# A change to a kernel

A Trainium2 kernel in raw Bass. Each change is traced through the code before it is run; then its result is given, and at the end why.

## The inputs

From the reference program:

~~~python
kernel_name = 'mk_xattn_seq_d4_seqx_r8_2d69d7'
~~~

The reference program's inputs, by name, type and shape:

~~~text
x: float32 [4, 512, 128]
ctx_1024: float32 [4, 154, 128]
itok_BxS2_4_31999: int32 [4, 154]
ctxb_2048x64: float32 [4, 154, 64]
L0_xattn_A: float32 [64, 64]
L0_xattn_Bmat: float32 [128, 64]
L0_xattn_Cmat: float32 [64, 128]
L0_xattn_W_in: float32 [128, 128]
L0_xattn_b_in: float32 [128]
L0_xattn_W_qkv: float32 [384, 128]
L0_xattn_b_qkv: float32 [384]
L0_xattn_W_o: float32 [128, 128]
L0_xattn_b_o: float32 [128]
L0_xattn_W_prog: float32 [128, 64]
L0_xattn_b_prog: float32 [128]
L0_xattn_g1: float32 [128]
L0_xattn_beta1: float32 [128]
L0_xattn_g2: float32 [128]
L0_xattn_beta2: float32 [128]
L1_xattn_W_qkv: float32 [384, 128]
L1_xattn_b_qkv: float32 [384]
L1_xattn_W_o: float32 [128, 128]
L1_xattn_b_o: float32 [128]
L1_xattn_ln_gamma: float32 [128]
L1_xattn_ln_beta: float32 [128]
L2_xattn_ln1_g: float32 [128]
L2_xattn_ln1_b: float32 [128]
L2_xattn_w_qkv: float32 [384, 128]
L2_xattn_w_prj1: float32 [128, 128]
L2_xattn_b_prj1: float32 [128]
L2_xattn_ln2_g: float32 [128]
L2_xattn_ln2_b: float32 [128]
L2_xattn_w_q: float32 [128, 128]
L2_xattn_w_kv: float32 [256, 128]
L2_xattn_w_prj2: float32 [128, 128]
L2_xattn_b_prj2: float32 [128]
L2_xattn_ln3_g: float32 [128]
L2_xattn_ln3_b: float32 [128]
L2_xattn_w_fc1: float32 [512, 128]
L2_xattn_b_fc1: float32 [512]
L2_xattn_w_fc2: float32 [128, 512]
L2_xattn_b_fc2: float32 [128]
L3_xattn_ln_g: float32 [128]
L3_xattn_ln_b: float32 [128]
L3_xattn_wq: float32 [128, 1024]
L3_xattn_bq: float32 [1024]
L3_xattn_wkv: float32 [128, 2048]
L3_xattn_bkv: float32 [2048]
L3_xattn_wo: float32 [1024, 128]
L3_xattn_bo: float32 [128]
~~~

## The kernel

This version passes the check below. Parts that the changes do not touch are left out, as marked.

~~~python
from contextlib import ExitStack
import numpy as np
import concourse.bass as bass
from concourse import mybir
F32 = mybir.dt.float32
BF16 = mybir.dt.bfloat16
ACT = mybir.ActivationFunctionType
ALU = mybir.AluOpType
AXX = mybir.AxisListType.X
B, T, D = 4, 512, 128
KV, KP = 154, 160
KL = KV - 128
C = 128
NCH = T // C
TOK = B * C
S = 64
HID = 512
EPS = 1e-5
HS3 = 64
E3 = 1024
BIG = -1.0e38
QPART = (0, 0, 0, 1, 1, 2)
KPART = (0, 1, 2, 0, 1, 0)
NCOMBO = len(QPART)
TURN_EARLY = 5
NAHEAD = 2
class Layer:
    def __init__(self, name, heads, hd, own_keys=False, causal=False):
        self.name, self.heads, self.hd = name, heads, hd
        self.own_keys, self.causal = own_keys, causal
        self.packs = heads // 4
        self.wide = hd == HS3
        self.per_tile = 1 if hd == 16 else 2
    def leftover(self, c):
        return not self.own_keys and not (self.causal and c == 0)
    def units(self, c):
        out = [("left", 0, 0)] if self.leftover(c) else []
        blocks = range(c + 1) if self.own_keys else range(1)
        return out + [("full", p, k) for p in range(self.packs) for k in blocks]
    def max_banks(self, c):
        n = self.keys(c)
        per = min(512 // n, self.heads)
        return [(h, min(per, self.heads - h)) for h in range(0, self.heads, per)]
    def keys(self, c):
        if self.own_keys:
            return (c + 1) * C
        return KV if self.leftover(c) else C
    def masked_block(self, c):
        if not self.causal:
            return None
        if self.own_keys:
            return c
        return 0 if c == 0 else None
    def masked_left(self, c):
        return self.causal and not self.own_keys and c == 1
L0 = Layer("L0", 8, 16)
L1 = Layer("L1", 16, 8)
L2S = Layer("L2S", 16, 8, own_keys=True, causal=True)
L2X = Layer("L2X", 16, 8)
L3 = Layer("L3", 16, HS3, causal=True)
ORDER = [L0, L1, L2S, L2X, L3]
SPLIT_ON_VECTOR = (L0, L1)
PARAMS = [
    [("L1bq", 1), ("L0g1", 1), ("L0be1", 1), ("L0bq", 1), ("L0bk", 1),
     ("L0bv", 1), ("L0wq", 128), ("L0wk", 128), ("L0wv", 128), ("L0wo", 128), ("L0bo", 128),
     ("L0g2", 1), ("L0be2", 1), ("L0win", 128), ("L0bin", 1), ("L0bmat", S), ("L0at", S),
     ("L0cp", 128), ("L0bprog", 128)],
    [("ctxT", B * KP), ("L1bk", 1), ("L1bv", 1), ("L1wq", 128), ("L1wk", 128), ("L1wv", 128),
     ("L1wo", 128), ("L1bo", 128), ("L1g", 128), ("L1b", 128),
     ("L2g1", 1), ("L2b1", 1), ("L2g2", 1), ("L2b2", 1), ("L2g3", 1), ("L2b3", 1),
     ("L2Swq", 128), ("L2Swk", 128), ("L2Swv", 128), ("L2Swo", 128), ("L2Sbo", 128),
     ("L2Xwq", 128), ("L2Xwk", 128), ("L2Xwv", 128), ("L2Xwo", 128), ("L2Xbo", 128),
     ("fc1", HID), ("bfc1", HID // 128), ("fc2", HID), ("bfc2", 128)],
    [("L3g", 1), ("L3b", 1), ("L3wq", E3), ("L3bq", E3 // 128), ("L3wk", E3), ("L3bk", E3 // 128),
     ("L3wv", E3), ("L3bv", E3 // 128), ("L3wo", E3), ("L3bo", 128)],
    [("ident", 128)],
]
EARLY = [("ctx", B * D), ("ctxl", B * D), ("probs", B * KV)]
CONSTS = [("identb", 128), ("maxsel", 16 * 128), ("leftsel", 4 * 128), ("mask", 128), ("maskT", 128), ("maskLT", 128)]
def columns(group):
    at, out = 0, {}
    for name, n in group:
        out[name] = (at, n)
        at += n
    return out, at
class Step:
    def __init__(self, kind, args, g0, g1, mx, u, f, l, o, nm, sp, ld, ln, xd, fi, op):
        self.kind, self.args = kind, args
        self.g0, self.g1, self.mx, self.u, self.f, self.l, self.o = g0, g1, mx, u, f, l, o
        self.nm, self.sp, self.ld, self.ln, self.xd, self.fi, self.op = nm, sp, ld, ln, xd, fi, op
def make_plan():
    count = dict.fromkeys("g0 g1 mx u f l o nm sp ld ln xd fi op".split(), 0)
    plan = []
    ended = {}
    closed = [0]
    needs = {}
    fill_no = {}
    todo, urgent = [], []
    def add(kind, *args, **events):
        plan.append(Step(kind, args, **count))
        for k, n in events.items():
            count[k] += n
    def later(kind, *args, **events):
        return lambda: add(kind, *args, **events)
    def split(layer, what, i, fill):
        add("split", layer, what, i, fill_no[fill], sp=1, ld=layer.per_tile * NCOMBO)
    def norm(what, c):
        return [later("ln", what, c), later("norm", what, c, ln=1)]
    def turn(what, c):
        add("turn", what, c, g0=1)
        needs["turned"] = count["g0"]
    def project(layer, what, i, fill):
        add("project", layer, what, needs["turned"], g1=1)
        split(layer, what, i, fill)
        needs["stack", i] = count["ld"]
    def own_values(i, c):
        add("own_values", c, fill_no["own keys"], needs["turned"], g0=1)
        needs["values", i] = count["g0"]
    def front(i):
        layer, c = instances[i]
        out = [] if layer is L1 else norm("x", c)
        if layer is L2S:
            out = [out[0], None, out[1], None]
        out.append(lambda: turn(layer, c))
        if layer is not L3:
            out.append(lambda: project(layer, "q", i, "start"))
        if layer.own_keys:
            out += [lambda: project(layer, "k", i, "own keys"), lambda: own_values(i, c)]
        return out
    def project3(c, b):
        def half(h):
            add("project3", c, b, h, needs["turned"], g1=1)
            needs["queries", c, b] = count["g1"]
        return [lambda: half(0), lambda: half(1)]
    def key_prep(layer, fill):
        def keys():
            add("keys", layer, g1=2)
            split(layer, "k", 0, fill)
            needs["keys", layer.name] = count["ld"]
        return [keys]
    def value_prep(layer, fill):
        def values():
            add("values", layer, fill_no[fill], g0=2)
            needs["values", layer.name] = count["g0"]
        return [values]
    def keys3(t, half):
        add("keys3", t, half, fill_no["layer 3"], g1=1)
        needs["keys", L3.name] = count["g1"]
    def values3(b, part):
        add("values3", b, part, fill_no["layer 3"], g0=1)
        needs["values", L3.name] = count["g0"]
    def fill(name, pieces=1):
        def piece(k):
            add("fill", name, k, pieces, fi=int(k == pieces - 1))
            fill_no[name] = count["fi"]
        return [lambda k=k: piece(k) for k in range(pieces)]
    def mlp(c):
        return norm("x", c) + [lambda: turn("mlp", c), lambda: add("mlp1", c, needs["turned"], g0=2, g1=2), later("mlp2", c, g0=1, xd=1)]
    def back(layer, c):
        out = [later("back", layer, c, g0=1, xd=1)]
        if layer is L0:
            out += norm("x", c) + [lambda: turn("u", c), lambda: add("u1", needs["turned"], g1=1), later("u2", c, g0=1)]
        if layer is L1:
            out += norm("x", c) + [later("affine", c, xd=1)]
        if layer is L2X:
            out += mlp(c)
        return out
    def maxima(batch, at, n):
        i, layer, c, b = batch
        n_banks = len(layer.max_banks(c))
        for m in range(n_banks * at // n, n_banks * (at + 1) // n):
            if layer.wide:
                loads, g1 = 0, max(needs["queries", c, b], needs["keys", L3.name])
            else:
                loads, g1 = max(needs["stack", i], 0 if layer.own_keys else needs["keys", layer.name]), 0
            add("max", layer, i, c, b, m, loads, g1, mx=1)
    def negmax(batch):
        add("negmax", batch[1], batch[3], nm=1)
    def negmaxT(batch):
        add("negmaxT", *batch, g1=1)
        needs["negmax", batch[0], batch[3]] = count["g1"]
    def is_ahead(batch):
        return batch[1] is L1 and batch[2] < NAHEAD
    def attend(batch, unit, scored):
        i, layer, c, b = batch
        if unit[0] == "left":
            return
        _, p, k = unit
        last_block = k == (c if layer.own_keys else 0)
        last_pack = p == layer.packs - 1
        closes = last_block and (layer.wide or last_pack)
        opens = k == 0 and (layer.wide or p == 0)
        values = needs["values", i if layer.own_keys else layer.name]
        add("attend", layer, c, b, p, k, scored, opens, last_block, values, o=int(closes))
        if closes:
            closed[0] = scored.f + 1
        if layer.wide:
            add("weigh3", c, b, p, closed[0])
            if p % 2:
                urgent.append(later("turn3", b, p // 2, count["o"], g0=1))
            if last_pack:
                urgent.append(later("out3", c, b, g0=1, xd=1))
    def run(first, end, tasks):
        batches = [(i, *instances[i], b) for i in range(first, end) for b in range(B)]
        if not is_ahead(batches[0]):
            maxima(batches[0], 0, 1)
            negmax(batches[0])
            negmaxT(batches[0])
        held = before = None
        for n, batch in enumerate(batches):
            i, layer, c, b = batch
            following = batches[n + 1] if n + 1 < len(batches) and not is_ahead(batches[n + 1]) else None
            todo.extend(tasks(i, b))
            units = layer.units(c)
            n_units = len(units)
            spread = max(1, n_units - 2)
            turned = needs["negmax", i, b]
            for k, unit in enumerate(units):
                turn_now = following and k == n_units - 1
                if turn_now and n_units > TURN_EARLY:
                    negmaxT(following)
                add("score", layer, i, c, b, unit, turned, u=1, f=int(unit[0] == "full"), l=int(unit[0] == "left"))
                scored = plan[-1]
                if turn_now and n_units <= TURN_EARLY:
                    negmaxT(following)
                if urgent:
                    urgent.pop(0)()
                if held is not None:
                    attend(*held)
                held = (batch, unit, scored)
                if following and k < spread:
                    maxima(following, k, spread)
                    if k == spread - 1:
                        negmax(following)
                if k == 0 and before and not before[1].wide:
                    add("attended0", before[1], closed[0])
                if before and not before[1].wide:
                    if k == 1:
                        add("attended1", before[1], before[3], g0=1)
                    if k == 2:
                        add("attended2", before[1], before[3], g1=1)
                        if before[3] == B - 1:
                            first, *rest = back(before[1], before[2])
                            urgent.append(first)
                            todo.extend(rest)
                slots = (B - b) * n_units - k
                held_up = (b == 0 and k == 0) or (urgent and not layer.wide)
                for _ in range(0 if held_up else min(len(todo), max(1, -(-len(todo) // slots)))):
                    step = todo.pop(0)
                    if step:
                        step()
            if b == B - 1:
                ended[i] = count["f"]
            before = batch
        attend(*held)
        i, layer, c, b = before
        if layer.wide:
            while urgent:
                urgent.pop(0)()
        else:
            add("attended0", layer, closed[0])
            add("attended1", layer, b, g0=1)
            add("attended2", layer, b, g1=1)
            todo.extend(back(layer, c))
    def flush():
        while todo:
            step = todo.pop(0)
            if step:
                step()
    instances = [(layer, c) for layer in ORDER for c in range(NCH)]
    at = {layer.name: NCH * n for n, layer in enumerate(ORDER)}
    keys_first, queries_second, the_rest = fill("start", 3)
    todo += [keys_first] + norm("ctx", 0) + [queries_second, later("ctx_turn", 0, g0=1)]
    todo += norm("ctxl", 0) + [later("ctx_turn", 1, g0=1), the_rest, later("biases"), later("operand", L0, op=1)]
    to_stats, *to_operands = front(0)
    todo += [to_stats] + key_prep(L0, "start") + to_operands + value_prep(L0, "start")
    flush()
    def tasks0(i, b):
        probs = [later("probs")] if i == 0 and b == 1 else []
        return front(i + 1) if b == 0 and i + 1 < NCH else probs
    run(0, NCH, tasks0)
    todo += fill("layer 1") + key_prep(L1, "layer 1") + value_prep(L1, "layer 1")
    for c in range(NCH):
        if c:
            todo.append(later("states", c - 1))
            todo.append(later("state_out", c - 1, g0=1, xd=1))
        if 0 < c <= NAHEAD:
            i = at["L1"] + c - 1
            todo.append(None)
            for step in front(i):
                todo += [step, None]
            todo += [None] * 8
            for b in range(B):
                batch = (i, L1, c - 1, b)
                banks = len(L1.max_banks(c - 1))
                todo += [lambda batch=batch, m=m, n=banks: maxima(batch, m, n) for m in range(banks)]
                todo += [lambda batch=batch: negmax(batch), None, lambda batch=batch: negmaxT(batch)]
        steps = range(max(1, c * C), (c + 1) * C)
        n_tasks, done = len(todo), 0
        for t in steps:
            add("scan", t)
            while done < n_tasks * (t - steps[0] + 1) // len(steps):
                step = todo.pop(0)
                done += 1
                if step:
                    step()
    add("states", NCH - 1)
    todo.append(later("state_out", NCH - 1, g0=1, xd=1))
    flush()
    steps3 = [lambda t=t, half=half: keys3(t, half) for t in range(8) for half in range(2)] + \
        [lambda b=b, part=part: values3(b, part) for b in range(B) for part in range(3)]
    def tasks1(i, b):
        layer, c = instances[i]
        if i + 1 == at["L3"]:
            return front(i + 1) if b == B - 2 else steps3[(c - 1)::NCH - 1] if b == 0 else []
        if b > 0:
            return []
        out = [] if layer is L1 and c + 1 < NAHEAD else front(i + 1)
        if layer is L1 and c == 0:
            out += [later("late_params")]
        if layer is L1 and c == NAHEAD:
            out = fill("own keys", 6) + out
        if layer is L2S and c == 1:
            out += key_prep(L2X, "layer 1") + value_prep(L2X, "layer 1")
        if layer is L2X and c == 0:
            out += fill("layer 3", 6) + [later("operand", L3, op=1)]
        if layer is L2X and c > 0:
            for n, step in enumerate(steps3[(c - 1)::NCH - 1]):
                out.insert(min(2 * n + 1, len(out)), step)
        return out
    run(at["L1"], at["L3"], tasks1)
    to_back, *last_mlp = todo
    urgent += project3(0, 0) + [to_back] + project3(0, 1)
# ... lines 334 to 336 left out
    def tasks3(i, b):
        c = instances[i][1]
        if c == 0:
            if b < 2:
                return project3(0, b + 2) + (front(i + 1) if b == 1 else [])
            return project3(1, 0) if b == 2 else project3(1, 1) + project3(1, 2)
        out = project3(c, B - 1) if b == 0 else []
        if c == 1 and b == 0:
            out += last_mlp
        if c + 1 < NCH:
            out += front(i + 1) if b == 0 else project3(c + 1, b - 1)
        return out
# ... lines 349 to 351 left out
def build(nc, x_dram, early_dram, params_dram, consts_dram, out_dram):
    plan, total, ended = make_plan()
    ctx = ExitStack()
    def sb(name, shape, dt=F32):
        return ctx.enter_context(nc.sbuf_tensor(name, shape, dt))
    def sem(name):
        return ctx.enter_context(nc.semaphore(name))
    with ctx:
# ... lines 360 to 364 left out
        def P(name):
            for (at, _), t in zip(places, par):
                if name in at:
                    o, n = at[name]
                    return t[:, o:o + n]
            raise KeyError(name)
        def K(name):
            o, n = const_at[name]
            return con[:, o:o + n]
        X = sb("residual", [128, NCH, B, D])
        Z = sb("normed", [128, B, D])
        XT = sb("normedT", [128, TOK])
        QF = sb("projected", [128, B * KP])
        SPL = sb("parts", [128, 3, B * KP], BF16)
        QS = sb("query_stack", [128, 2, 8, TOK], BF16)
        Q3 = QS[:, :, :, :].rearrange("p a g n -> p (a g n)").bitcast(F32).rearrange("p (g n) -> p g n", g=8)
        KAW = sb("key_stack", [128, 16 * B * KP // 2])
        KA = KAW[:, :].bitcast(BF16).rearrange("p (h n) -> p h n", h=16)
        ARENA = sb("own_key_stack", [128, 16 * B * T // 2 + 64])
        KS = ARENA[:, 0:16 * B * T // 2].bitcast(BF16).rearrange("p (c h n) -> p c h n", c=NCH, h=16)
        K3 = ARENA[:, 0:16 * B * KP].rearrange("p (h n) -> p h n", h=16)
        V3L = ARENA[:, 16 * B * KP:16 * (B * KP + 260)].rearrange("p (b k n) -> p b k n", b=B, k=4)
        HT = ARENA[:, 16 * (B * KP + 260):16 * (B * KP + 260) + 4 * TOK].rearrange("p (j n) -> p j n", j=4)
        UT = ARENA[:, 0:T * B].rearrange("p (t b) -> p t b", b=B)
        ZT = ARENA[:, T * B:2 * T * B].rearrange("p (t b) -> p t b", b=B)
        SS = ARENA[:, 2 * T * B:3 * T * B].rearrange("p (b t) -> p b t", b=B)
        early_at, n_early = columns(EARLY)
        EA = ARENA[:, 3 * T * B:3 * T * B + n_early]
        def early(name):
            o, n = early_at[name]
            return EA[:, o:o + n].rearrange("p (b n) -> p b n", b=B)
        VW = sb("values", [128, B * 16 * 16 + B * 4 * 128])
        VA = VW[:, 0:B * 16 * 16].rearrange("p (b h n) -> p b h n", b=B, h=16)
        VAL = VW[:, B * 16 * 16:].rearrange("p (b k n) -> p b k n", b=B, k=4)
        CTX3 = VW[:, 0:E3]
        C3T = VW[:, E3:2 * E3].rearrange("p (t n) -> p t n", t=8)
        VAR = sb("values_arena", [128, B * 16 * 65])
        V0 = VAR[:, 0:B * 8 * 32].rearrange("p (b h n) -> p b h n", b=B, h=8)
        V0L = VAR[:, B * 8 * 32:2 * B * 8 * 32].rearrange("p (b k n) -> p b k n", b=B, k=2)
        VS = VAR[:, 0:B * NCH * 256].rearrange("p (b c h n) -> p b c h n", b=B, c=NCH, h=16)
        V3 = VAR[:, 0:B * 16 * 65].rearrange("p (b h n) -> p b h n", b=B, h=16)
        ZC = sb("normed_ctx", [128, B, KP])
        CT0, CT3 = VAR[:, 2 * B * 256:2 * B * 256 + B * KP].rearrange("p (b n) -> p b n", b=B), ZC
        PR = sb("probs", [128, 3, 512])
        PL = sb("probs_left", [128, 2, 512])
        OS = sb("attended", [128, 2, 512])
        CTK = sb("attended_tok", [128, 2, D])
        CXT = sb("attendedT", [128, TOK])
        NMX = sb("negmax", [128, 2, 16])
        NMR = sb("negmax_rest", [128, 16])
        NM3 = sb("negmax_parts", [128, 2, 128], BF16)
        NMTA = VAR[:, 3072:3072 + NAHEAD * B * C // 2].bitcast(BF16).rearrange("p (k n) -> p k n", n=C)
        NMT = sb("negmaxT", [128, 2, 128], BF16)
        REC = sb("reciprocals", [128, 16])
        ST = sb("stats", [128, B, 6])
        MV = sb("mean_var", [128, B, 2])
        RS = sb("rstd", [128, 3, B])
        PM = sb("probs_sum", [128, B])
        SB = sb("scaled_bias", [128, 16])
        parts_dram = nc.dram_tensor("parts_dram", [3, 128, B * KP], BF16).ap()
        banks = [ctx.enter_context(nc.psum_tensor(f"bank{i}", [128, 512], F32)) for i in range(8)]
# ... lines 426 to 437 left out
        split_ready, operand_ready, fills, x_done = sem("split_ready"), sem("operand_ready"), sem("fills"), sem("x_done")
        bias_ready = sem("scaled_bias_ready")
        au_ready, silu_ready, y_ready, states_ready = sem("au_ready"), sem("silu_ready"), sem("y_ready"), sem("states_ready")
        def wait(eng, s, n):
            if n > 0:
                eng.wait_ge(s, n)
        def group(name):
            return next(i for i, (at, _) in enumerate(places) if name in at)
        def last_use(layer):
            return {L0: 0, L1: ended.get(NCH - 1), L2X: ended.get(2 * NCH - 1)}[layer]
        def q_op(layer, i, h, b):
            t = h // layer.per_tile
            src = Q3[:, h // 2, :] if layer.wide else QS[:, i % 2, t, :]
            return src[:, b * C:(b + 1) * C]
        def k_op(layer, h, b, lo, n):
            if layer.wide:
                return K3[:, h, b * KP + lo:b * KP + lo + n]
            if layer.own_keys:
                return KS[:, lo // C:(lo + n) // C, h, b * C:(b + 1) * C]
            return KA[:, h, b * KP + lo:b * KP + lo + n]
        def splits_on_vector(layer):
            return layer in SPLIT_ON_VECTOR
        def negmax_turned(layer, c, b):
            return NMTA[:, c * B + b, :] if layer is L1 and c < NAHEAD else NMT[:, b % 2, :]
        def v_ops(layer):
            return {L0: (V0, V0L), L1: (VA, VAL), L2X: (VA, VAL), L3: (V3, V3L)}[layer]
        block = ctx.enter_context(nc.Block())
        @block.sync
        def _(sp):
            def load_x(c):
                sp.dma_start(X[:, c, :, :], x_dram[:, c * C:(c + 1) * C, :].rearrange("b t f -> t b f")).then_inc(x_in[c], 16)
# ... lines 469 to 519 left out
        def _(pool):
            steps = [0]
            def link(ins):
                steps[0] += 1
                ins.then_inc(pool_step, 1)
                pool.wait_ge(pool_step, steps[0])
            def put(out, value):
                link(nc.gpsimd.memset(out, value))
            def last_put(out, value, n):
                nc.gpsimd.memset(out, value).then_inc(fills, 1)
                pool.wait_ge(fills, n)
            def ones_left(t, at, width, stride):
                return [t[32 * j:32 * j + KL, :, :, j * stride + at:j * stride + at + width] for j in range(4)]
            for st in plan:
                if st.kind == "fill":
# ... lines 535 to 549 left out
                    elif name == "layer 1":
# ... lines 551 to 557 left out
                        last_put(last, 1.0, n)
                    elif name == "own keys":
                        if piece == 0:
                            pool.wait_ge(g0_full, st.g0)
# ... lines 562 to 595 left out
        def _(pe):
            def mm(out, lhsT, rhs, start=True, stop=True):
                return nc.tensor.matmul(out, lhsT, rhs, start=start, stop=stop, skip_group_check=True)
            def parameters(name):
                pe.wait_ge(par_in[group(name)], 16)
            def operand(layer):
                return P("ctxT").rearrange("p (b n) -> p b n", b=B) if layer in (L1, L2X) else CT0
            parameters("ident")
            for st in plan:
# ... lines 605 to 612 left out
                elif k == "turn":
# ... lines 614 to 618 left out
                    for b in range(B):
                        src = X[:, c, b, :] if what is L1 else Z[:, b, :]
                        ins = nc.tensor.transpose(G0[:, b * C:(b + 1) * C], src, P("ident"))
                    ins.then_inc(g0_full, 1)
                elif k == "project":
                    layer, what, turned = st.args
                    pe.wait_ge(g0_free, turned)
                    wait(pe, g1_free, st.g1)
                    parameters(f"{layer.name}w{what}")
                    mm(G1[:, :], P(f"{layer.name}w{what}"), XT[:, :]).then_inc(g1_full, 1)
                elif k == "own_values":
                    pe.wait_ge(g0_free, st.g0)
                    for b in range(B):
                        ins = mm(G0[:, b * D:(b + 1) * D], XT[:, b * C:(b + 1) * C], P("L2Swv"))
                    ins.then_inc(g0_full, 1)
                elif k == "project3":
# ... lines 635 to 641 left out
                    ins.then_inc(g1_full, 1)
                elif k == "keys":
                    layer = st.args[0]
                    wait(pe, operand_ready, st.op)
# ... lines 646 to 683 left out
                elif k == "max":
                    layer, i, c, b, m, loads, g1 = st.args
                    h0, n_h = layer.max_banks(c)[m]
                    n = layer.keys(c)
                    if m == 0:
                        wait(pe, stacked, 16 * loads)
# ... lines 690 to 692 left out
                    for h in range(h0, h0 + n_h):
# ... lines 694 to 698 left out
                        ins = mm(out, q, k_op(layer, h, b, 0, n))
                        if layer.masked_block(c) is not None:
                            ins = mm(bank[:, o + n - C:o + n], K("identb"), K("mask"), start=False)
                        elif layer.masked_left(c):
# ... lines 703 to 710 left out
                elif k == "score":
# ... lines 712 to 727 left out
                    else:
                        for j in range(4):
                            h = 4 * p + j
                            out = bank[:, j * C:(j + 1) * C]
                            keys = k_op(layer, h, b, kb * C, C)
                            mm(out, keys[:, 0, :] if layer.own_keys else keys, q_op(layer, i, h, b), stop=False)
                            if layer.masked_block(c) == kb:
                                mm(out, K("identb"), K("maskT"), start=False, stop=False)
# ... lines 736 to 845 left out
        def _(act):
            def affine_copy(out, in_, bias=None, scale=1.0):
                if bias is None:
                    return nc.scalar.activation(out, in_, ACT.Copy, scale=scale)
                return nc.scalar.activation(out, in_, ACT.Identity, bias=bias, scale=scale)
            act.wait_ge(par_in[0], 16)
            for st in plan:
                k = st.kind
                if k == "project":
                    layer, what, _ = st.args
                    act.wait_ge(g1_full, st.g1 + 1)
                    wait(act, split_ready, st.sp)
                    wait(act, g0_full, st.g0)
                    bias = None
                    if layer is L0:
                        act.wait_ge(bias_ready, 1)
                        bias = SB[:, 0:1]
                    elif layer is L1:
                        act.wait_ge(bias_ready, 1)
                        bias = SB[:, 1:2]
                    affine_copy(QF[:, 0:TOK], G1[:, :], bias, float(layer.hd) ** -0.5 if what == "q" else 1.0)\
                        .then_inc(g1_free, 1)
                elif k == "project3":
# ... lines 869 to 875 left out
                    ins.then_inc(g1_free, 1)
                elif k == "keys":
                    layer = st.args[0]
                    wait(act, split_ready, st.sp)
                    wait(act, g0_full, st.g0)
                    for half in range(2):
                        act.wait_ge(g1_full, st.g1 + half + 1)
                        affine_copy(QF[:, half * 2 * KP:(half + 1) * 2 * KP], G1[:, 0:2 * KP],
                                    None if layer is L2X else P(f"{layer.name}bk")).then_inc(g1_free, 1)
                elif k == "keys3":
                    t, half, filled = st.args
# ... lines 887 to 914 left out
                elif k == "attended2":
                    layer, b = st.args
                    act.wait_ge(g1_full, st.g1 + 1)
                    bias = P(f"{layer.name}bv") if layer in (L0, L1) else None
                    affine_copy(CXT[:, b * C:(b + 1) * C], G1[:, 0:C], bias).then_inc(g1_free, 1)
                elif k == "u1":
# ... lines 921 to 941 left out
        def _(dve):
            steps = [0]
            def link(ins):
                steps[0] += 1
                ins.then_inc(dve_step, 1)
                dve.wait_ge(dve_step, steps[0])
            def over_batches(row):
                return row.unsqueeze(1).broadcast_to([128, B, D])
            def split3(parts, x, rest):
                link(nc.vector.tensor_copy(parts[0], x))
                link(nc.vector.tensor_tensor(rest, x, parts[0], ALU.subtract))
                link(nc.vector.tensor_copy(parts[1], rest))
                return nc.vector.tensor_tensor(parts[2], rest, parts[1], ALU.subtract)
            for st in plan:
                k = st.kind
                if k == "biases":
                    dve.wait_ge(par_in[0], 16)
                    nc.vector.tensor_scalar(SB[:, 1:2], P("L1bq"), L1.hd ** -0.5, None, ALU.mult)
                    nc.vector.tensor_scalar(SB[:, 0:1], P("L0bq"), L0.hd ** -0.5, None, ALU.mult).then_inc(bias_ready, 1)
                elif k == "probs":
                    dve.wait_ge(early_in[2], 16)
                    link(nc.vector.tensor_reduce(PM[S:128, :], early("probs")[S:128, :, :], AXX, ALU.add))
                    link(nc.vector.tensor_scalar(SS[S:128, :, :], PM[S:128, :].unsqueeze(2).broadcast_to([S, B, T]),
                                                 1.0 / KV, None, ALU.mult))
                elif k == "ln":
                    what, c = st.args
# ... lines 968 to 980 left out
                    link(ins)
                    nc.vector.tensor_scalar(RS[0:p, 0, :], MV[0:p, :, 1], EPS, None, ALU.add).then_inc(var_ready, 1)
                elif k == "norm":
                    what, c = st.args
# ... lines 985 to 997 left out
                elif k == "operand":
                    layer = st.args[0]
                    g, be = ("L0g1", "L0be1") if layer is L0 else ("L3g", "L3b")
                    dve.wait_ge(g0_free, st.g0)
                    dve.wait_ge(par_in[group(g)], 16)
                    if layer is L3:
                        for t in range(8):
                            ins = nc.vector.tensor_scalar(SB[:, 2 + t:3 + t], P("L3bq")[:, t:t + 1], HS3 ** -0.5, None, ALU.mult)
                        ins.then_inc(bias_ready, 1)
                    nc.vector.tensor_scalar((CT0 if layer is L0 else CT3)[:, :, :], ZC[:, :, :], P(g), P(be), ALU.mult, ALU.add).then_inc(operand_ready, 1)
                elif k == "turn":
                    what, c = st.args
                    dve.wait_ge(g0_full, st.g0 + 1)
                    wait(dve, g1_full, st.g1)
                    if what is L1:
                        nc.vector.tensor_copy(XT[:, :], G0[:, :]).then_inc(g0_free, 1)
                    else:
                        g, be = {L0: ("L0g1", "L0be1"), "u": ("L0g2", "L0be2"), L2S: ("L2g1", "L2b1"),
                                 L2X: ("L2g2", "L2b2"), "mlp": ("L2g3", "L2b3"), L3: ("L3g", "L3b")}[what]
                        nc.vector.tensor_scalar(XT[:, :], G0[:, :], P(g), P(be), ALU.mult, ALU.add).then_inc(g0_free, 1)
                elif k == "split" and splits_on_vector(st.args[0]):
# ... lines 1019 to 1022 left out
                    split3([SPL[:, s, 0:n] for s in range(3)], QF[:, 0:n], QF[:, 0:n]).then_inc(split_ready, 1)
                elif k == "own_values":
                    c, filled, _ = st.args
                    dve.wait_ge(g0_full, st.g0 + 1)
# ... lines 1027 to 1057 left out
                elif k == "max":
                    layer, i, c, b, m, _, _ = st.args
                    h0, n_h = layer.max_banks(c)[m]
                    n = layer.keys(c)
                    dve.wait_ge(mx_full, st.mx + 1)
                    nc.vector.tensor_reduce(NMX[:, b % 2, h0:h0 + n_h],
# ... lines 1064 to 1128 left out
def kernel(**inputs):
# ... lines 1130 to 1133 left out
    def column(v):
        return np.ascontiguousarray(v.reshape(-1, 128).T)
    def row(v):
        return np.broadcast_to(v[None, :], (128, v.shape[0]))
    def cut(w, n):
        return [p.T for p in np.split(w, n, axis=0)]
    def low(v):
        return np.concatenate([v, np.zeros((128 - v.shape[0],) + v.shape[1:], f32)], axis=0)
    ctx = a["ctx_1024"]
    padded = np.concatenate([ctx, np.repeat(ctx[:, -1:], KP - KV, axis=1)], axis=1)
    w = {"ident": np.eye(128, dtype=f32),
# ... lines 1145 to 1147 left out
         "probs": np.concatenate([np.zeros((S, B * KV), f32),
                                  a["ctxb_2048x64"].transpose(2, 0, 1).reshape(S, B * KV)], axis=0)}
    l0 = lambda n: a["L0_xattn_" + n]
    w["L0wq"], w["L0wk"], w["L0wv"] = cut(l0("W_qkv"), 3)
    w["L0bq"], w["L0bk"], w["L0bv"] = (column(v) for v in np.split(l0("b_qkv"), 3))
# ... lines 1153 to 1157 left out
    w["L0bprog"] = row(l0("b_prog"))
    l1 = lambda n: a["L1_xattn_" + n]
    w["L1wq"], w["L1wk"], w["L1wv"] = cut(l1("W_qkv"), 3)
    w["L1bq"], w["L1bk"], w["L1bv"] = (column(v) for v in np.split(l1("b_qkv"), 3))
    w["L1wo"], w["L1bo"] = l1("W_o").T, row(l1("b_o"))
    w["L1g"], w["L1b"] = row(l1("ln_gamma")), row(l1("ln_beta"))
    l2 = lambda n: a["L2_xattn_" + n]
    for n in (1, 2, 3):
        w[f"L2g{n}"], w[f"L2b{n}"] = column(l2(f"ln{n}_g")), column(l2(f"ln{n}_b"))
# ... lines 1167 to 1173 left out
    w["bfc2"] = row(l2("b_fc2"))
    l3 = lambda n: a["L3_xattn_" + n]
    w["L3g"], w["L3b"] = column(l3("ln_g")), column(l3("ln_b"))
    w["L3wq"], w["L3bq"] = l3("wq"), column(l3("bq"))
# ... lines 1178 to 1181 left out
    def packed(names):
        for n, cols in names:
            assert w[n].shape == (128, cols), (n, w[n].shape)
        return np.ascontiguousarray(np.concatenate([w[n] for n, _ in names], axis=1))
# ... lines 1186 to 1190 left out
    for h in range(16):
        for part in range(3):
            maxsel[16 * part + h, h] = 1
            leftsel[16 * part + h, h // 4, h % 4] = 1
    later = (r[None, :] > q[:, None])
    left = (r[:, None] % 32 > q[None, :])
    consts = {"identb": np.eye(128), "maxsel": maxsel.reshape(128, -1), "leftsel": leftsel.reshape(128, -1),
              "mask": later * BIG, "maskT": later.T * BIG, "maskLT": left * BIG}
# ... lines 1199 to 1202 left out
    ap = {n: nc.dram_tensor(f"in_{n}", v.shape, mybir.dt.from_np(v.dtype), kind="ExternalInput").ap()
          for n, v in arrays.items()}
    out = nc.dram_tensor("out", (B, T, D), F32, kind="ExternalOutput").ap()
# ... lines 1206 to 1209 left out
~~~

## The check

Each version is built for the chip and then run in the instruction-level simulator with its race detector on. The run must end, and the outputs must be finite and agree with the reference within bounds. A version can fail by a data race, a semaphore race, a deadlock, NaN or inf, wrong values, a read of memory that it has not written, or a refusal by the build. The simulator fills memory that was never written with NaN and refuses most reads of bytes that still belong to an earlier tile.

## Change 1, to the kernel above

~~~diff
--- before.py
+++ after.py
@@ -22,6 +22,7 @@
 QPART = (0, 0, 0, 1, 1, 2)
 KPART = (0, 1, 2, 0, 1, 0)
 NCOMBO = len(QPART)
+PAUSE = 1
 TURN_EARLY = 5
 NAHEAD = 2
 class Layer:
@@ -59,7 +60,7 @@
 L2X = Layer("L2X", 16, 8)
 L3 = Layer("L3", 16, HS3, causal=True)
 ORDER = [L0, L1, L2S, L2X, L3]
-SPLIT_ON_VECTOR = (L0, L1)
+SPLIT_ON_VECTOR = (L0, L1, L2S)
 PARAMS = [
     [("L1bq", 1), ("L0g1", 1), ("L0be1", 1), ("L0bq", 1), ("L0bk", 1),
      ("L0bv", 1), ("L0wq", 128), ("L0wk", 128), ("L0wv", 128), ("L0wo", 128), ("L0bo", 128),
@@ -119,13 +120,11 @@
     def front(i):
         layer, c = instances[i]
         out = [] if layer is L1 else norm("x", c)
-        if layer is L2S:
-            out = [out[0], None, out[1], None]
         out.append(lambda: turn(layer, c))
         if layer is not L3:
             out.append(lambda: project(layer, "q", i, "start"))
         if layer.own_keys:
-            out += [lambda: project(layer, "k", i, "own keys"), lambda: own_values(i, c)]
+            out += [lambda: own_values(i, c)] + [None] * PAUSE + [lambda: project(layer, "k", i, "own keys")]
         return out
     def project3(c, b):
         def half(h):
~~~

### Trace

1. The hunks.
 - `PAUSE = 1` is a new constant, used only in `front`.
 - `SPLIT_ON_VECTOR` gains `L2S`: its q and k splits (QF, SPL, `split_ready`) move to VectorE.
 - In `front`, the `None` entries around `norm` for L2S go. `own_values` (G0, XT, VS, `g0_full`) moves ahead of the k projection (G1, QF, SPL, KS), with one `None` between them.

2. Name check. `PAUSE` is defined at module level before `make_plan` runs. `[None] * PAUSE` gives one idle entry, and both `flush` and `run` test `if step:`. No build error arises here.

3. Does the k projection still enter the plan before its maxima? Old list: ln, None, norm, None, turn, q, k, own, with k seventh. New list: ln, norm, turn, q, own, None, k, with k again seventh. `maxima` for the next instance starts at b = 3, k = 0.
 - Tightest case, L2S c = 0: `units` gives 4 entries. At b = 0, k = 0 is held up, k = 1 runs one task, k = 2 is held up because `attended2` puts `back` in `urgent`, and k = 3 pops it and runs one. That makes 2 tasks.
 - The list then has 5 left plus the 3 from L1's `rest`. b = 1 runs 4, reaching task 6, and b = 2, k = 0 runs task 7, the k projection.
 - `needs["stack", i]` therefore includes the k loads before b = 3.
 - First instance: L1 c = 3 has 5 units per batch, so there is more room. Last instance: L2S c = 2 has 12 units per batch.

4. Is `own_values` safe before project k? PE executes `pe.wait_ge(g0_free, st.g0)`. The preceding `turn` raised g0, so st.g0 is at least `needs["turned"]`, and XT is written. `L2Swv` lies in the same parameter group as `L2Swq`, which the preceding q project waited for with `parameters(...)`. The stationary and moving operands are unchanged.

5. XT is now last read by project k. Can the next `turn` overwrite it early? DVE waits `g0_full` at st.g0 + 1 and `wait(dve, g1_full, st.g1)`; st.g1 counts the k projection. The write is held until that matmul finishes.

6. ACT's project k has `wait(act, g0_full, st.g0)`, and st.g0 now includes `own_values`. Could this cycle? PE issues `own_values` earlier in plan order, waiting only for older `g0_free` counts. ACT's q project precedes it. DVE's q split needs that q evacuation; DVE's `own_values` then needs PE and the earlier "own keys" fill. The k split follows. Every edge points backward in the plan or within one step, so there is no cycle.

7. VS shares VAR with NMTA: NMTA is 3072 to 3584, while VS spans 0 to 4096. Does moving `own_values` reach NMTA while L1 uses it? NMTA serves L1 c < 2. The six fill pieces come at L1 c = 2, and the L2S front only at L1 c = 3. `own_values` carries `fill_no["own keys"]`, so the order against the fill stays. Later calls write another c slot than the instance attending. `needs["values", i]` is taken after its own g0 increment, so readers wait for it.

8. Moving the split: `split_ready` now alternates between VectorE and GpSimd when L2X's key preparation falls inside L2S c = 1. Can two increments float? ACT waits `split_ready` at st.sp before refilling QF, so split n + 1 has no input until split n has signalled. QF is overwritten only after that wait.

9. Operands. `split3` links its first three instructions and signals on the fourth, giving the semaphore waits that the Trainium skill demands on VectorE even for same-engine dependences. QF and SPL are in SBUF, all starting at partition 0, so quadrants agree. L1 already uses these dtypes and buffers.

10. The four lines of the vector split that choose n and wait for the ACT copy and SPL's DMA are left out; so is the GpSimd branch. The visible call passes `st.args` with layer and `what`, and its count n indexes buffers of 640 columns. No fault can be drawn from unseen lines.

11. Removing the idle entries around `norm`: `todo` is FIFO, so ln, norm and turn keep their order against L1's later ln, norm, affine. X[c + 1] was made by an earlier affine; for c = 3 that affine runs during L2S c = 0, before its front in c = 2. Only spacing changes.

12. Weighing: no printed line gives a fault. The riskiest new access is VectorE's L2S split writing SPL and QF among GpSimd's L2X split; ACT's `wait(act, split_ready, st.sp)` closes the QF side, with the SPL waits unseen. The late k projection closes by the count in step 3. The forecast is a pass.

Verdict before the run: it passes the check (chance of passing: 82 in 100).

### Result

The version passed the check.

## Why change 1 passed

A near version failed with a data race:

~~~text
RaceCondition: Single-core race (core 0)
WRITE(own_key_stack) without proper synchronization with prior op READ(own_key_stack) which is PE instruction #3350, but this WRITE is only synchronized with PE instructions through #3333. The current op is SDMA packets on HWDGE queue of SP (qSPDynamicHW) engines 0,1,2,3,4,5,6,7 (#152 on engine 0).
Prior Instruction I-5523 :  PE Matmult wait:S[max_scores_free]>=163 out=[dt.float32@bank0_set:[[512, 128], [1, 256]]] in=[dt.bfloat16@own_key_stack_set+4096:[[32896, 128], [8192, 2], [1, 128]], dt.bfloat16@query_stack_set+6144:[[8192, 128], [1, 128]]] start_tensor_calc=True stop_tensor_calc=True tile_size=(128, 128) tile_position=(0, 0) 
[cut]
~~~

From that version to this one:

~~~diff
--- before.py
+++ after.py
@@ -23,5 +23,5 @@
 KPART = (0, 1, 2, 0, 1, 0)
 NCOMBO = len(QPART)
-PAUSE = 5
+PAUSE = 1
 TURN_EARLY = 5
 NAHEAD = 2
@@ -61,5 +61,5 @@
 L3 = Layer("L3", 16, HS3, causal=True)
 ORDER = [L0, L1, L2S, L2X, L3]
-SPLIT_ON_VECTOR = (L0, L1)
+SPLIT_ON_VECTOR = (L0, L1, L2S)
 PARAMS = [
     [("L1bq", 1), ("L0g1", 1), ("L0be1", 1), ("L0bq", 1), ("L0bk", 1),
~~~

`maxima` reads `needs["stack", i]` when it adds a max, and PE waits for it only `if m == 0`. So the k projection, whose split adds the loads, must be planned before the next instance's first max.

The tightest place is L2S c = 0, with 4 units per batch and spread 2. It runs 2 tasks in b = 0, then 4 each in b = 1 and b = 2: 10 before b = 3 starts the maxima. `[None] * PAUSE` decides the place: with `PAUSE = 1` the k projection is seventh.

With `PAUSE = 5` it is eleventh. It then runs in b = 3, k = 0, after banks 0 to 3 of the 8 were planned. Bank 4 follows the projection in the plan, but has no wait of its own for the loads.

The message fits. Read as elements, `own_key_stack_set+4096` with `[8192, 2]` is h = 8, b = 0 over two blocks, and `query_stack_set+6144` is slot 1, t = 4: bank 4 of L2S c = 1. The SP write is likely that instance's key load. The rule comes from the code and the message. The `SPLIT_ON_VECTOR` hunk leaves the plan's order alone, so it likely plays no part.

On a chip. No chip run of this version is shown, and a pass in the simulator leaves that open.

The trace in hindsight. The forecast was right. Step 3 decided it: the recount agrees, with 2 tasks in b = 0, six by the end of b = 1 and the seventh, the k projection, at b = 2, k = 0, ahead of the maxima in b = 3. Step 3 did not quote `if m == 0`, the guard that leaves bank 4 without a wait for the loads, and step 12 ranked the SPL writes above the place in the list. Step 10 set aside left-out lines of the vector split, and the SPL waits in step 12 stayed unseen; the pass settles both for the simulator only. `PAUSE = 4` would put the projection tenth, still in time by this count; not run.

To carry over. When a planner's tasks are reordered or padded, count the slots until the first consumer is planned, and check whether its wait value is fixed at that moment and issued only once per group, as under `if m == 0`.
